# A change to a kernel

A Trainium2 kernel in raw Bass. Each change is traced through the code before it is run; then its result is given, and at the end why.

## The inputs

From the reference program:

~~~python
kernel_name = 'mk_audio_tower_d2_tok_audfeat768_r4_bfa199'
~~~

The reference program's inputs, by name, type and shape:

~~~text
x: float32 [16, 256, 192]
L0_tok_Wqkv: float32 [192, 576]
L0_tok_bqkv: float32 [576]
L0_tok_Wproj: float32 [192, 192]
L0_tok_bproj: float32 [192]
L0_attn_W_qkv: float32 [192, 576]
L0_attn_W_proj: float32 [192, 192]
L0_attn_b_proj: float32 [192]
L0_attn_gamma: float32 [192]
L0_attn_beta: float32 [192]
L0_attn_random_features: float32 [64, 16]
L0_ffn_Wg: float32 [3, 192]
L0_ffn_W1: float32 [3, 192, 768]
L0_ffn_b1: float32 [3, 768]
L0_ffn_W2: float32 [3, 768, 192]
L0_ffn_b2: float32 [3, 192]
L1_attn_A: float32 [192, 16]
L1_attn_W_delta: float32 [192, 192]
L1_attn_delta_bias: float32 [192]
L1_attn_W_B: float32 [3072, 192]
L1_attn_W_C: float32 [3072, 192]
L1_ffn_W1: float32 [128, 192]
L1_ffn_b1: float32 [128]
L1_ffn_W2: float32 [192, 128]
L1_ffn_b2: float32 [192]
L1_ffn_Wo: float32 [192, 192]
L1_ffn_bo: float32 [192]
L1_ffn_gamma: float32 [192]
L1_ffn_beta: float32 [192]
~~~

## The kernel

This version passes the check below. Parts that the changes do not touch are left out, as marked.

~~~python
from contextlib import ExitStack
import concourse.bass as bass
from concourse import mybir
fp32 = mybir.dt.float32
fp16 = mybir.dt.float16
i32 = mybir.dt.int32
ALU = mybir.AluOpType
ACT = mybir.ActivationFunctionType
AX = mybir.AxisListType
NB, NRAW, C = 16, 256, 192
P = 128
CR = C - P
W, NQ = 2, 64
T = W * NQ
H, D = 12, 16
HP = H // 2
VC = 2 * D + 1
M = 64
E, F = 3, 768
FT = F // P
N = 16
I = 128
GB = 4
G = NB // GB
GT = GB * T
# ... lines 26 to 32 left out
A_Q, A_V, A_P = 3 * C, 3 * C + 6 * P, 3 * C + 6 * P + C
STG = 1280
SC = STG // P
NCH = 2 + E + NS // SC
# ... lines 37 to 40 left out
        self.sem, self.per = sem, per
def wait(e, signal, g, k):
    assert 1 <= k <= signal.per, k
    e.wait_ge(signal.sem, g * signal.per + k)
def again(e, signal, g, k, back=1):
# ... lines 46 to 48 left out
def tower(nc, x_t, w_att0, w_att1, w_exp, b_exp, w_scan, tproj_in, tbq_in, tbv_in, rows_in, rf_in, wg_in, w2_in, b2_in,
          a_in, dbias_in, fw1_in, fw2_in, fwo_in, fb_in, out):
    ctx = ExitStack()
    with ctx:
        def sb(name, shape, dt=fp32):
            return ctx.enter_context(nc.sbuf_tensor(name, shape, dt))
        def once(name):
            return ctx.enter_context(nc.semaphore(name))
        def signal(name, per):
            return Signal(ctx.enter_context(nc.semaphore(name)), per)
# ... lines 59 to 63 left out
        pairmask = sb("pairmask", [P, 2, D + 1])
        feat = sb("feat", [P, 4, M])
        featrow = sb("featrow", [P, M])
        tbq_a, tbq_r = sb("tbq_a", [P, 2]), sb("tbq_r", [CR, 2])
        tbv = sb("tbv", [HP * D, 2])
        tproj = sb("tproj", [HP * D, 2, C])
# ... lines 70 to 72 left out
        wg_a, wg_r = sb("wg_a", [P, E]), sb("wg_r", [CR, E])
        w1_h, w1_l = sb("w1_h", [P, E * F], fp16), sb("w1_l", [P, E * F], fp16)
        w1_d = sb("w1_d", [P, E * F], fp16)
        w1_e = sb("w1_e", [P, E * F], fp16)
        b2_row = sb("b2_row", [1, E * C])
        w2 = sb("w2", [P, E * FT * C])
# ... lines 79 to 87 left out
        x_h, x_l = sb("x_h", [P, 2, GT], fp16), sb("x_l", [P, 2, GT], fp16)
        x_d = sb("x_d", [P, 2, GT], fp16)
        x_e = sb("x_e", [P, 2, GT], fp16)
        s_x, s_dt = sb("s_x", [P, 2, GT]), sb("s_dt", [P, 2, GT])
        xn = sb("xn", [P, GB, C + CR])
# ... lines 93 to 97 left out
        t_v = sb("t_v", [P, 2, W * HP, VC])
        p_v = sb("p_v", [P, GB, H, D + 1])
        def carve(arena, layout):
            at, views = 0, []
            for rows_, *dims in layout:
                n = 1
                for d in dims:
                    n *= d
                v = arena[0:rows_, at:at + n]
                if len(dims) == 2:
                    v = v.rearrange("p (a b) -> p a b", b=dims[1])
                elif len(dims) == 3:
                    v = v.rearrange("p (a b c) -> p a b c", b=dims[1], c=dims[2])
                views.append(v)
                at += n
            return views
        t_qa, t_ka = sb("t_qa", [P, W, P]), sb("t_ka", [P, W, P])
        t_qr, t_kr = sb("t_qr", [CR, W, P]), sb("t_kr", [CR, W, P])
        t_qx, t_qxr = t_qa[:, :, 0:NQ], t_qr[:, :, 0:NQ]
        t_qm, t_qmr = sb("t_qm", [P, W, 8, NQ]), sb("t_qmr", [CR, W, 4, NQ])
# ... lines 118 to 127 stand in the diff
        m_l, m_ls, m_e, m_eq = (sb(f"m_{n}", [P, GB, E]) for n in ("l", "ls", "e", "eq"))
        m_mx, m_sum, m_w = sb("m_mx", [P, GB]), sb("m_sum", [P, GB]), sb("m_w", [P, GB])
        m_t = sb("m_t", [P, 2, GB])
        m_idx = sb("m_idx", [P, GB], i32)
        NA_, NW, NH = 3, 3, 3
        scan_arena = sb("scan_arena", [P, (NA_ + NW + NH + 2) * GT])
        s_a, s_w, s_h, s_acc = carve(scan_arena, [(P, NA_, GT), (P, NW, GT), (P, NH, GT), (P, 2, GT)])
        stage, = carve(scan_arena, [(P, 2, 2, STG)])
        rows, fwoT_a, fwoT_r, fw2_a, fw2_r, tbv_b, fb2_a, fb2_r, fb2_ab, fb2_rb, b_stage = carve(arena, [
            (1, ROWS, C), (P, C), (CR, C), (P, I), (CR, I), (HP * D, 2, P), (P, 1), (CR, 1), (P, P), (CR, P), (P, 2, F)])
        k_xa, k_xr, f_h, k_xn = carve(scan_arena, [(P, GT), (CR, GT), (I, GT), (P, GB, C)])
# ... lines 139 to 141 left out
        ps = ctx.enter_context(nc.psum_tensor("ps", [P, 8, 512], fp32))
        def bank(n, rows_=P, a=0, b=512):
            return ps[0:rows_, n, a:b]
# ... lines 145 to 158 left out
                                    signal("t_exp", 3 * GB))
        t_pT, t_pTa, t_pTd = signal("t_pT", 3 * GB), signal("t_pTa", 2 * GB), signal("t_pTd", GB)
        t_ops, t_rden, t_on = signal("t_ops", GB), signal("t_rden", GB), signal("t_on", 2 * GB)
        t_oT, t_oTs, t_y, t_h = signal("t_oT", GB), signal("t_oTs", GB), signal("t_y", GB), signal("t_h", GB)
        gT = signal("gT", 4)
        g_hi, g_lo = signal("g_hi", 8), signal("g_lo", 8)
# ... lines 165 to 172 stand in the diff
                                             signal("m_st", 9), signal("m_ex", 1))
        m_up, m_act, m_dn, m_res = signal("m_up", GB), signal("m_act", 2 * GB), signal("m_dn", GB), signal("m_res", GB)
        s_xc, s_dps, s_zs = signal("s_xc", 2), signal("s_dps", 2), signal("s_zs", 2)
        s_abs, s_exp, s_ln, s_dlt = signal("s_abs", 1), signal("s_exp", 1), signal("s_ln", 1), signal("s_dlt", 1)
        s_as, s_ws, s_wxs, s_a0 = signal("s_as", NT), signal("s_ws", NT), signal("s_wxs", NT), signal("s_a0", NT)
        s_bps, s_cps = signal("s_bps", NT), signal("s_cps", NT)
# ... lines 179 to 183 left out
        f_up, f_rl, f_dn, f_b = signal("f_up", 1), signal("f_rl", 1), signal("f_dn", 2), signal("f_b", 2)
        f_g, f_be, f_out, o_out = signal("f_g", 1), signal("f_be", 1), signal("f_out", 1), signal("o_out", 16)
        CHUNKS = [[(0, j) for j in range(4)], [(1, j) for j in range(4)], [(0, 4), (0, 5), (1, 4), (1, 5)]]
        S_BANK = (1, 2, 1)
        T_BANK = (2, 1, 2)
        ROT = (5, 3, 4)
# ... lines 190 to 197 stand in the diff
            return ((0, 1) if g >= G - 2 and i % 2 else (6, 7))[c]
        def program(attention, middle, scan, setup=None):
# ... lines 200 to 217 stand in the diff
            landed[c % 2] += 16 * (3 if 2 <= c < 2 + E else 1)
            D_STAGE.append(landed[c % 2])
        def chunk_tiles(c):
            if c < 2:
                r = slice(0, A_Q) if c == 0 else slice(A_Q, AW)
                return aw_h[:, r], aw_l[:, r], aw_d[:, r], WS
            if c < 2 + E:
                r = slice(F * (c - 2), F * (c - 1))
                return w1_h[:, r], w1_l[:, r], w1_d[:, r], ES
            r = slice(SC * (c - 2 - E), SC * (c - 1 - E))
# ... lines 228 to 231 left out
        def _(e):
            def load_chunk(c):
                if c >= 2:
                    e.wait_ge(c_hi[c - 2], 2 if c - 2 not in range(2, 2 + E) else 5)
                    e.wait_ge(c_lo[c - 2], 2 if c - 2 not in range(2, 2 + E) else 3)
                if c < 2:
                    src = (w_att0, w_att1)[c]
                elif c < 2 + E:
                    src = w_exp[c - 2, :, :, :]
                else:
                    src = w_scan[c - 2 - E, :, :, :]
                n = src.shape[-1]
                e.dma_start(stage[:, c % 2, :, 0:n], src if c >= 2 else src[:, :, :]).then_inc(d_stage[c % 2], 16)
                if 2 <= c < 2 + E:
# ... lines 246 to 285 left out
            for b, c in enumerate(range(7, NCH)):
# ... lines 287 to 305 left out
        def _(e):
            tt = e.tensor_tensor
# ... lines 308 to 316 left out
            e.affine_select(out=headmask[:, :], in_=headmask[:, :], compare_op=ALU.is_ge, fill=0.0, base=0,
                            pattern=[[-D, 8]], channel_multiplier=1).then_inc(c_mask, 1)
            e.affine_select(out=pairmask[:, :, :], in_=pairmask[:, :, :], compare_op=ALU.is_ge, fill=0.0, base=0,
                            pattern=[[-M, 2], [0, D + 1]], channel_multiplier=1).then_inc(c_mask, 1)
            e.wait_ge(c_mask, 5)
            e.affine_select(out=headmask[:, :], in_=headmask[:, :], compare_op=ALU.is_ge, fill=0.0, base=D - 1,
                            pattern=[[D, 8]], channel_multiplier=-1).then_inc(c_mask, 1)
            e.affine_select(out=pairmask[:, :, :], in_=pairmask[:, :, :], compare_op=ALU.is_ge, fill=0.0, base=M - 1,
                            pattern=[[M, 2], [0, D + 1]], channel_multiplier=-1).then_inc(c_mask, 1)
            e.wait_ge(c_mask, 7)
            tt(halfmask[:, :], headmask[:, 0:4], headmask[:, 4:8], ALU.add).then_inc(c_mask, 1)
            e.memset(minus_half[:, :], -0.5).then_inc(c_mem, 1)
            e.memset(t_v[:, :, :, 2 * D:VC], 1.0).then_inc(c_mem, 1)
            e.memset(p_v[:, :, :, D:D + 1], 1.0).then_inc(c_mem, 1)
            e.wait_ge(c_mem, 6)
            def split_x(g, b):
# ... lines 333 to 340 left out
                tt(tx_l[:, n, :], x_raw[:, 0, :], tx_h[:, n, 0, :], ALU.subtract).then_inc(x_lo.sem, 1)
                tt(tx_e[:, n, :], x_raw[0:CR, 1, :], tx_h[0:CR, n, 1, :], ALU.subtract).then_inc(x_lo.sem, 1)
            def queries(g, b):
# ... lines 344 to 346 left out
                tt(t_qm[:, :, :, :], t_qx[:, :, :].unsqueeze(2).to_broadcast([P, W, 8, NQ]),
                   headmask[:, :].unsqueeze(1).unsqueeze(3).to_broadcast([P, W, 8, NQ]), ALU.mult).then_inc(t_qmask.sem, 1)
                wait(e, t_qmax, g, 2 * b + 2)
                tt(t_qmr[:, :, :, :], t_qxr[:, :, :].unsqueeze(2).to_broadcast([CR, W, 4, NQ]),
                   headmask[0:CR, 0:4].unsqueeze(1).unsqueeze(3).to_broadcast([CR, W, 4, NQ]), ALU.mult).then_inc(t_qmask.sem, 1)
            def rstd(g, k):
                wait(e, ln_aggr, g, GB * (k + 1))
                e.tensor_scalar(ln_ve[:, :], ln_mv[:, :, 1], EPS, None, ALU.add).then_inc(ln_eps.sem, 1)
                wait(e, ln_eps, g, k + 1)
                tt(ln_rs[:, :], ln_ve[:, :], minus_half[:, :], ALU.pow).then_inc(ln_rstd.sem, 1)
            def duplicate(g, k, n):
                wait(e, ln_norm, g, GB * (k + 1))
                e.tensor_copy(xn[:, :, C:C + CR], xn[:, :, P:C]).then_inc(ln_dup.sem, 1)
            def bcast(row):
                return bc[:, row, :].unsqueeze(1).to_broadcast([P, GB, C])
            def attention(g):
                if g == 0:
                    split_x(g, 0)
                split_x(g, 1)
                yield
                yield
                queries(g, 0)
                yield
                for b in range(GB):
                    if b + 2 < GB:
                        split_x(g, b + 2)
                    yield
                    yield
                    yield
                    yield
                    if b + 1 < GB:
                        queries(g, b + 1)
                    yield
                    yield
                    yield
                if g + 1 < G:
                    split_x(g + 1, 0)
                yield
                yield
            def middle(g):
                rstd(g, 0)
                yield
                duplicate(g, 0, 0)
                yield
                for _ in range(7):
                    yield
                wait(e, p_fq, g, HP)
                if g == 0:
                    e.wait_ge(c_bcs, 5)
                tt(p_xb[:, :, :], xn[:, :, 0:C], bcast(R_AB), ALU.add).then_inc(p_xbs.sem, 1)
# ... lines 397 to 403 stand in the diff
                yield
                yield
                yield
                rstd(g, 1)
                yield
                yield
                yield
                rstd(g, 2)
                yield
                duplicate(g, 2, 1)
                yield
                for _ in range(7):
                    yield
                rstd(g, 3)
                yield
                duplicate(g, 3, 2)
                yield
                for _ in range(3):
                    yield
            def add_product(g, k):
# ... lines 424 to 431 left out
                else:
                    tt(s_acc[:, half, :], s_acc[:, half, :], s_h[:, k % NH, :], ALU.add).then_inc(s_sum.sem, 1)
            def weigh(g, i):
# ... lines 435 to 437 left out
                tt(s_w[:, i % NW, :], s_w[:, i % NW, :], s_x[:, i // N1, :], ALU.mult).then_inc(s_wxs.sem, 1)
                e.memset(s_a[:, i % NA_, :].rearrange("p (b t) -> p b t", t=T)[:, :, 0:1], 0.0).then_inc(s_a0.sem, 1)
            def scan_step(g, slot):
# ... lines 441 to 450 left out
                elif tail in (1, 6):
                    k = int(tail == 6)
                    wait(e, kn_aggr, g, GB * (k + 1))
                    e.tensor_scalar(kn_ve[:, :], kn_mv[:, :, 1], EPS, None, ALU.add).then_inc(kn_eps.sem, 1)
                    wait(e, kn_eps, g, k + 1)
                    tt(kn_rs[:, :], kn_ve[:, :], minus_half[:, :], ALU.pow).then_inc(kn_rstd.sem, 1)
                elif tail == 4:
                    wait(e, kn_norm, g, GB)
                    tt(h[:, g % 3, :, :], h[:, g % 3, :, :], bcast(R_FBETA), ALU.add).then_inc(f_be.sem, 1)
            def scan(g):
                for slot in range(S_SEGS):
                    scan_step(g, slot)
                    yield
            program(attention, middle, scan)
        @block.scalar
        def _(e):
            act = e.activation
            def split_chunk(c):
                w_hi, _, w_d, scale = chunk_tiles(c)
# ... lines 470 to 473 left out
                if 2 <= c < 2 + E:
# ... lines 475 to 479 left out
            def evac_qk(g, b, dst_q, dst_k, ps_bank, r, bias, done, made):
# ... lines 481 to 484 left out
                for j, dst in enumerate((dst_q, dst_k)):
                    act(dst[:, :, :].rearrange("p w t -> p (w t)"), bank(ps_bank, r, 256 * j, 256 * j + 256), ACT.Identity,
                        bias=bias[:, j:j + 1], scale=1 / WS).then_inc(done.sem, 1)
            def evac_v(g, b):
# ... lines 489 to 493 left out
                act(t_v[:, b % 2, :, 0:2 * D], bank(0, P, 0, W * C).rearrange("p (n d) -> p n d", d=2 * D), ACT.Copy,
                    scale=1 / WS).then_inc(t_vs.sem, 1)
            def hi_parts(g, n):
                q = g % 2
                wait(e, gT, g, n + 1)
                act(x_h[:, q, :], bank(3), ACT.Copy).then_inc(g_hi.sem, 1)
                act(x_d[:, q, :], bank(4), ACT.Copy).then_inc(g_hi.sem, 1)
            def attention(g):
                def exp_chunk(b, c):
                    wait(e, t_sub, g, 3 * b + c + 1)
                    act(t_p[:, 4 * c:4 * c + 4, :], t_p[:, 4 * c:4 * c + 4, :], ACT.Exp, scale=D ** -0.5).then_inc(t_exp.sem, 1)
                def keep_transposed(b, c):
                    wait(e, t_pT, g, 3 * b + c + 1)
                    act(t_p[:, 4 * c:4 * c + 4, :].rearrange("p a b -> p (a b)"), bank(T_BANK[c]), ACT.Copy).then_inc(t_pTa.sem, 1)
                if g == 0:
                    e.wait_ge(d_tok, 16 * 4)
                    e.wait_ge(c_mem, 6)
                evac_qk(g, 0, t_qa, t_ka, 0, P, tbq_a, t_ea, t_qka)
                yield
                evac_qk(g, 0, t_qr, t_kr, 0, CR, tbq_r, t_er, t_qkr)
                yield
                evac_v(g, 0)
                yield
                for b in range(GB):
                    yield
                    exp_chunk(b, 0)
                    yield
                    exp_chunk(b, 1)
                    yield
                    exp_chunk(b, 2)
                    keep_transposed(b, 0)
                    if b + 1 < GB:
                        evac_qk(g, b + 1, t_qa, t_ka, 0, P, tbq_a, t_ea, t_qka)
                    yield
                    if b + 1 < GB:
                        evac_qk(g, b + 1, t_qr, t_kr, 0, CR, tbq_r, t_er, t_qkr)
                    keep_transposed(b, 1)
                    yield
                    if b + 1 < GB:
                        evac_v(g, b + 1)
                    yield
                    yield
                yield
                yield
            def middle(g):
# ... lines 539 to 542 left out
                for half in range(2):
                    for j in range(3 * half, 3 * half + 3):
                        wait(e, p_qk, g, j + 1)
                        act(p_f[64:P, j, :], ps[64:P, ROT[j % 3], :], ACT.Square, scale=1 / WS).then_inc(p_sq.sem, 1)
                    yield
                for j in range(2):
                    wait(e, p_vps, g, j + 1)
                    act(p_v[:, 2 * j:2 * j + 2, :, 0:D],
                        bank(ROT[j], P, 0, 2 * C).rearrange("p (b n d) -> p b n d", b=2, n=H), ACT.Copy,
                        scale=1 / WS).then_inc(p_vs.sem, 1)
                yield
                for j in range(HP):
                    wait(e, p_fq, g, j + 1)
# ... lines 556 to 569 stand in the diff
                    yield
                hi_parts(g, 2)
                yield
                wait(e, m_st, g, 3)
                act(m_e[:, :, :], m_ls[:, :, :], ACT.Exp).then_inc(m_ex.sem, 1)
                yield
# ... lines 576 to 591 left out
                act(s_u[:, :, :], s_u[:, :, :], ACT.Exp, scale=-1.0).then_inc(s_exp.sem, 1)
# ... lines 593 to 595 left out
            def scan_exp(g, i):
# ... lines 597 to 600 left out
                act(s_a[:, i % NA_, :], s_dt[:, i // N1, :], ACT.Exp, scale=a_all[:, i:i + 1]).then_inc(s_as.sem, 1)
# ... lines 602 to 629 left out
            def scan(g):
                for slot in range(S_SEGS):
                    scan_step(g, slot)
                    yield
            def setup(s):
                for c in SETUP[s]:
                    split_chunk(c)
                    yield
            split_chunk(0)
            program(attention, middle, scan, setup)
        @block.tensor
        def _(e):
            mm, tr = nc.tensor.matmul, nc.tensor.transpose
# ... lines 643 to 648 left out
            mm(bank(5, P, 0, C), one, rows[0:1, R_TPROJ, :], start=True, stop=False)
            for s in range(2):
                mm(bank(5, P, 0, C), tbv_b[:, s, :], tproj[:, s, :], start=False, stop=s == 1)
            mm(bank(5, P, C, 2 * C), one, rows[0:1, R_AB, :], start=True, stop=True)
            for n in (0, 1):
                mm(bank(6, P, C * n, C * n + C), one, rows[0:1, 2 + n, :], start=True, stop=True)
                mm(bank(7, P, C * n, C * n + C), one, rows[0:1, 5 + n, :], start=True, stop=True)
            mm(bank(4, P, 0, C), one, rows[0:1, R_FBO, :], start=True, stop=False)
            mm(bank(4, P, 0, C), fb2_ab[:, :], fwoT_a[:, :], start=False, stop=False)
            mm(bank(4, P, 0, C), fb2_rb[:, :], fwoT_r[:, :], start=False, stop=True)
            mm(bank(4, P, C, 2 * C), fw2_a[:, :], fwoT_a[:, :], start=True, stop=False)
            mm(bank(4, P, C, 2 * C), fw2_r[:, :], fwoT_r[:, :], start=False, stop=True).then_inc(c_bcast, 1)
            def split_mm(o, a, b):
                mm(o, a[0], b[0], start=True, stop=False)
                mm(o, a[0], b[1], start=False, stop=False)
                mm(o, a[1], b[0], start=False, stop=False)
                mm(o, a[2], b[2], start=False, stop=False)
                return mm(o, a[3], b[3], start=False, stop=True)
# ... lines 667 to 687 left out
            def values(g, b):
                wait(e, t_er, g, 2 * b + 2)
                for w in range(W):
                    last = split_mm(bank(0, P, C * w, C * w + C), raw_x(b, P * w, P), weights(2 * C, C))
                last.then_inc(t_vps.sem, 1)
            def out_transposed(g, b):
                wait(e, t_on, g, 2 * b + 2)
                for w in range(W):
                    last = tr(bank(0, HP * D, P * w, P * w + P), t_o[:, HP * w:HP * w + HP, :].rearrange("p a b -> p (a b)"), ident[:, :])
                last.then_inc(t_oT.sem, 1)
            def out_projected(g, b):
                wait(e, t_oTs, g, b + 1)
                for s in range(2):
                    last = mm(bank(0, P, 0, C), t_ot[:, s, :, :], tproj[:, s, :], start=s == 0, stop=s == 1)
                last.then_inc(t_y.sem, 1)
            def scores(g, b, c):
# ... lines 704 to 714 left out
                for k, (w, j) in enumerate(CHUNKS[c]):
                    o = bank(S_BANK[c], P, P * k, P * k + P)
                    if j < 4:
                        last = mm(o, t_qm[:, w, 2 * j:2 * j + 2, :], t_ka[:, w, :], start=True, stop=True)
                    else:
                        last = mm(o, t_qmr[:, w, 2 * j - 8:2 * j - 6, :], t_kr[:, w, :], start=True, stop=True)
                last.then_inc(t_s.sem, 1)
            def weights_transposed(g, b, c):
# ... lines 723 to 727 left out
                for k in range(4):
                    last = tr(bank(T_BANK[c], P, P * k, P * k + P), t_p[:, 4 * c + k, :], ident[:, :])
                last.then_inc(t_pT.sem, 1)
            def weighted_values(g, b):
# ... lines 732 to 734 left out
                for c in range(3):
# ... lines 736 to 739 left out
                    for k, (w, j) in enumerate(CHUNKS[c]):
                        n = w * HP + j
                        last = mm(bank(0, P, VC * n, VC * n + VC), t_p[:, 4 * c + k, :], t_v[:, b % 2, n, :], start=True, stop=True)
                last.then_inc(t_ops.sem, 1)
            def to_channels(src):
                for b in range(GB):
                    tr(bank(3, P, T * b, T * b + T), src[:, b, 0:P], ident[:, :])
                for b in range(GB):
                    last = tr(bank(4, P, T * b, T * b + T), src[:, b, P:C + CR], ident[:, :])
                return last
            def attention(g):
                if g == 0:
                    e.wait_ge(c_lo[0], 2)
                    e.wait_ge(c_hi[0], 2)
                    e.wait_ge(c_bcs, 5)
                queries_keys_a(g, 0)
                yield
                queries_keys_r(g, 0)
                yield
                values(g, 0)
                yield
                for b in range(GB):
                    scores(g, b, 0)
                    scores(g, b, 1)
                    if b:
                        out_transposed(g, b - 1)
                    yield
                    scores(g, b, 2)
                    yield
                    if b:
                        out_projected(g, b - 1)
                    weights_transposed(g, b, 0)
                    yield
                    if b + 1 < GB:
                        queries_keys_a(g, b + 1)
                    weights_transposed(g, b, 1)
                    yield
                    if b + 1 < GB:
                        queries_keys_r(g, b + 1)
                    weights_transposed(g, b, 2)
                    yield
                    if b + 1 < GB:
                        values(g, b + 1)
                    yield
                    weighted_values(g, b)
                    yield
                out_transposed(g, GB - 1)
                yield
                out_projected(g, GB - 1)
                yield
            def middle(g):
# ... lines 791 to 799 left out
                to_channels(xn).then_inc(gT.sem, 1)
# ... lines 801 to 803 left out
                if g == 0:
                    for c in range(1, 2 + E):
# ... lines 806 to 809 left out
                def qk_tile(j):
# ... lines 811 to 813 left out
                    split_mm(bank(ROT[j % 3]), weights(A_Q + P * j, P), group_x(q, 0, GT)).then_inc(p_qk.sem, 1)
# ... lines 815 to 820 left out
                for b in range(GB):
# ... lines 822 to 824 left out
                    last = split_mm(bank(ROT[b // 2], P, C * (b % 2), C * (b % 2) + C), group_x(q, T * b, T), weights(A_V, C))
                    if b % 2:
                        last.then_inc(p_vps.sem, 1)
                yield
                for j in range(HP):
# ... lines 830 to 836 left out
                    mm(bank(ROT[(j + 2) % 3]), feat[:, 2 * (j % 2):2 * (j % 2) + 2, :], p_f[:, j // 2, :], start=True,
                       stop=True).then_inc(p_fq.sem, 1)
                    if j % 2:
                        yield
                def features_k(b):
                    if b:
                        wait(e, p_ek, g, b)
                    else:
                        wait(e, p_eq, g, HP)
                    for j in range(3):
                        last = mm(bank(3 + j // 2, P, 256 * (j % 2), 256 * (j % 2) + 256), p_f[:, 3 + j, T * b:T * b + T],
                                  feat[:, :, :], start=True, stop=True)
                    last.then_inc(p_fk.sem, 1)
                features_k(0)
                yield
                for b in range(GB):
# ... lines 853 to 859 stand in the diff
                    last.then_inc(p_kvp.sem, 1)
# ... lines 861 to 872 stand in the diff
                yield
                wait(e, g_hi, g, 4)
                wait(e, g_lo, g, 4)
                for b in range(GB):
                    last = split_mm(bank(ROT[b // 2], P, C * (b % 2), C * (b % 2) + C), group_x(q, T * b, T), weights(A_P, C))
                    if b % 2:
                        last.then_inc(p_pr.sem, 1)
                for _ in range(6):
                    yield
                wait(e, ln_dup, g, 2)
                to_channels(xn).then_inc(gT.sem, 1)
                yield
                wait(e, m_prod, g, 2)
                wait(e, g_hi, g, 6)
                wait(e, g_lo, g, 6)
                mm(bank(5, P, 0, GB * E), ones[:, :], m_pa[:, :, :], start=True, stop=False)
                mm(bank(5, P, 0, GB * E), ones[0:CR, :], m_pr[:, :, :], start=False, stop=True).then_inc(m_log.sem, 1)
                yield
# ... lines 891 to 898 stand in the diff
                        at = bass.ds(chosen[b] * F + P * f, P)
                        last = split_mm(bank(3 + f // 4, P, P * (f % 4), P * (f % 4) + P),
                                        (w1_h[:, at], w1_l[:, at], w1_d[:, at], w1_e[:, at]), group_x(q, T * b, T, P))
                    last.then_inc(m_up.sem, 1)
                def down(b):
                    wait(e, m_act, g, 2 * (b + 1))
# ... lines 905 to 907 left out
                    for f in range(FT):
                        mm(o, m_h[:, b % 2, P * f:P * f + P], w2[:, bass.ds(chosen[b] * (FT * C) + C * f, C)],
                           start=f == 0, stop=False)
                    mm(o, one, b2_row[0:1, bass.ds(chosen[b] * C, C)], start=False, stop=True).then_inc(m_dn.sem, 1)
# ... lines 912 to 922 left out
                to_channels(xn).then_inc(gT.sem, 1)
# ... lines 924 to 934 left out
            def scan_product(o, n, q):
                return split_mm(o, (sw_h[:, n, :], sw_l[:, n, :], sw_d[:, n, :], sw_d[0:CR, n, :]), group_x(q, 0, GT))
            def scan_b(g, i):
# ... lines 938 to 943 left out
                elif i == 0:
                    again(e, f_b, g, 2)
                    again(e, f_rl, g, 1)
                    if g == 0:
                        e.wait_ge(c_bcs, 5)
                        for c in range(2 + E, NCH):
# ... lines 950 to 960 left out
            def scan_step(g, slot):
# ... lines 962 to 970 left out
                elif tail == 0:
                    wait(e, s_sum, g, NT)
                    wait(e, s_pr, g, NT)
                    for b in range(GB):
                        o, c = C * (b % 2), slice(T * b, T * b + T)
                        tr(bank(6 + b // 2, P, o, o + P), s_acc[:, 0, c], ident[:, :])
                        last = mm(bank(6 + b // 2, P, o + P, o + C), s_acc[:, 1, c], fold[:, :], start=True, stop=True)
                        if b % 2:
                            last.then_inc(s_yT.sem, 1)
                elif tail == 3:
                    wait(e, kn_norm, g, GB)
                    for b in range(GB):
                        tr(bank(6, P, T * b, T * b + T), k_xn[:, b, 0:P], ident[:, :])
                    for b in range(GB):
                        last = tr(bank(7, CR, T * b, T * b + T), k_xn[:, b, P:C], ident[:, :])
                    last.then_inc(kT.sem, 1)
                elif tail == 4:
                    wait(e, kTa, g, 1)
                    wait(e, kTr, g, 1)
                    mm(bank(6), fw1_a[:, :], k_xa[:, :], start=True, stop=False)
                    mm(bank(6), fw1_r[:, :], k_xr[:, :], start=False, stop=True).then_inc(f_up.sem, 1)
                elif tail == 5:
                    wait(e, f_rl, g, 1)
                    for b in range(GB):
                        last = mm(bank((7, 6)[b // 2], P, C * (b % 2), C * (b % 2) + C), f_h[:, T * b:T * b + T], fw21[:, :],
                                  start=True, stop=True)
                        if b % 2:
                            last.then_inc(f_dn.sem, 1)
            def scan(g):
                for slot in range(S_SEGS):
                    scan_step(g, slot)
                    yield
            program(attention, middle, scan)
        @block.vector
        def _(e):
            tt, ts, stt = e.tensor_tensor, e.tensor_scalar, e.scalar_tensor_tensor
# ... lines 1007 to 1012 left out
            tt(tbv_b[:, :, :], tbv[:, :].unsqueeze(2).to_broadcast([HP * D, 2, P]),
               ones[0:HP * D, :].unsqueeze(1).to_broadcast([HP * D, 2, P]), ALU.mult).then_inc(c_cols, 1)
            ts(fb2_ab[:, :], ones[:, :], fb2_a[:, 0:1], None, ALU.mult).then_inc(c_cols, 1)
            ts(fb2_rb[:, :], ones[0:CR, :], fb2_r[:, 0:1], None, ALU.mult).then_inc(c_cols, 1)
            e.wait_ge(c_ident, 2)
            tt(fold[:, :], ident[:, 0:CR], ident[:, CR:P], ALU.add).then_inc(c_ra, 1)
# ... lines 1019 to 1021 left out
            ts(ra_all[:, :], a_all[:, :], WS, None, ALU.mult).then_inc(c_ra, 1)
            tt(feat[:, :, :], featrow[:, :].unsqueeze(1).to_broadcast([P, 4, M]),
               halfmask[:, :].unsqueeze(2).to_broadcast([P, 4, M]), ALU.mult).then_inc(c_feat, 1)
            e.wait_ge(c_ra, 2)
            e.reciprocal(ra_all[:, :], ra_all[:, :]).then_inc(c_ra, 1)
# ... lines 1027 to 1034 left out
            def split_chunk(c):
# ... lines 1036 to 1038 left out
                e.wait_ge(c_hi[c], 2 if not 2 <= c < 2 + E else 5)
                stt(out=w_lo, in0=stage[:, c % 2, 0, 0:n], scalar=scale, in1=w_hi, op0=ALU.mult, op1=ALU.subtract).then_inc(c_lo[c], 1)
                stt(out=w_d[64:P], in0=stage[64:P, c % 2, 1, 0:n], scalar=scale, in1=w_d[64:P], op0=ALU.mult,
                    op1=ALU.subtract).then_inc(c_lo[c], 1)
                if 2 <= c < 2 + E:
                    r = slice(F * (c - 2), F * (c - 1))
                    stt(out=w1_e[96:97, r], in0=b_stage[96:97, c % 2, :], scalar=scale, in1=w1_e[96:97, r],
                        op0=ALU.mult, op1=ALU.subtract).then_inc(c_lo[c], 1)
# ... lines 1047 to 1053 left out
            def ln_apply(g, k, dst, src, mv, rs, aggr, rstd, norm):
                wait(e, aggr, g, GB * (k + 1))
                wait(e, rstd, g, k + 1)
                for b in range(GB):
                    ts(dst[:, b, 0:C], src[:, b, :], mv[:, b, 0:1], rs[:, b:b + 1], ALU.subtract, ALU.mult).then_inc(norm.sem, 1)
            def moments(g, k, src, ready):
                ln_moments(g, k, src, ln_st, ln_mv, ln_stats, ln_aggr, ready)
            def apply(g, k, src):
                ln_apply(g, k, xn, src, ln_mv, ln_rs, ln_aggr, ln_rstd, ln_norm)
            def lo_parts(g, n):
                q = g % 2
                wait(e, g_hi, g, 2 * n + 2)
                tt(x_l[:, q, :], bank(3), x_h[:, q, :], ALU.subtract).then_inc(g_lo.sem, 1)
                tt(x_e[0:CR, q, :], bank(4, CR), x_d[0:CR, q, :], ALU.subtract).then_inc(g_lo.sem, 1)
            def query_max(g, b):
                wait(e, t_ea, g, 2 * b + 2)
                tt(t_qx[:, :, :], t_qa[:, :, 0:NQ], t_qa[:, :, NQ:P], ALU.max).then_inc(t_qmax.sem, 1)
                wait(e, t_er, g, 2 * b + 2)
                tt(t_qxr[:, :, :], t_qr[:, :, 0:NQ], t_qr[:, :, NQ:P], ALU.max).then_inc(t_qmax.sem, 1)
            def transposed_out(g, b):
                wait(e, t_oT, g, b + 1)
                e.tensor_copy(t_ot[:, :, :, :].rearrange("p s w q -> p w s q"),
                              bank(0, HP * D, 0, W * P).rearrange("p (w s q) -> p w s q", w=W, s=2)).then_inc(t_oTs.sem, 1)
            def pooled(g, b):
# ... lines 1078 to 1080 left out
                tt(h[:, g % 3, b, :], bank(0, P, 0, C), bc[:, R_TPROJ, :], ALU.add).then_inc(t_h.sem, 1)
            def attention(g):
                def less_max(b, c):
# ... lines 1084 to 1091 left out
                    tt(t_p[:, r, :], chunk, t_mx[:, r].unsqueeze(2).to_broadcast([P, 4, P]), ALU.subtract).then_inc(t_sub.sem, 1)
# ... lines 1093 to 1096 left out
                for b in range(GB):
# ... lines 1098 to 1115 left out
                    o = bank(0, P, 0, W * HP * VC).rearrange("p (n c) -> p n c", c=VC)
                    e.reciprocal(t_rd[:, :], o[:, :, 2 * D]).then_inc(t_rden.sem, 1)
# ... lines 1118 to 1120 left out
                    for s in range(2):
                        r = slice(64 * s, 64 * s + 64)
                        tt(t_o[r, :, :], o[r, :, D * s:D * s + D], t_rd[r, :].unsqueeze(2).to_broadcast([64, W * HP, D]),
                           ALU.mult).then_inc(t_on.sem, 1)
# ... lines 1125 to 1129 left out
            def middle(g):
# ... lines 1131 to 1138 left out
                for half in range(2):
                    for j in range(3 * half, 3 * half + 3):
                        wait(e, p_qk, g, j + 1)
                        ts(p_f[0:64, j, :], ps[0:64, ROT[j % 3], :], 1 / WS, None, ALU.mult).then_inc(p_cp.sem, 1)
                    yield
                for _ in range(5):
# ... lines 1145 to 1168 stand in the diff
                for j in range(2):
                    wait(e, p_pr, g, j + 1)
                    stt(out=p_y[:, 2 * j:2 * j + 2, :], in0=bank(ROT[j], P, 0, 2 * C).rearrange("p (b c) -> p b c", b=2),
                        scalar=1 / WS, in1=p_xb[:, 2 * j:2 * j + 2, :], op0=ALU.mult, op1=ALU.add).then_inc(p_ys.sem, 1)
                yield
                moments(g, 1, p_y, lambda b: wait(e, p_ys, g, b // 2 + 1))
# ... lines 1175 to 1178 left out
                tt(p_y[:, :, :], xn[:, :, 0:C], bc[:, R_AG, :].unsqueeze(1).to_broadcast([P, GB, C]), ALU.mult).then_inc(p_g.sem, 1)
                wait(e, p_g, g, 1)
                wait(e, p_be, g, 1)
                tt(hg, hg, p_y[:, :, :], ALU.add).then_inc(p_h.sem, 1)
# ... lines 1183 to 1193 left out
                for o, a, wg, r in ((m_pa, m_ma, wg_a, P), (m_pr, m_mr, wg_r, CR)):
                    tt(o[:, :, :], a[:, :].unsqueeze(2).to_broadcast([r, GB, E]), wg[:, :].unsqueeze(1).to_broadcast([r, GB, E]),
                       ALU.mult).then_inc(m_prod.sem, 1)
# ... lines 1197 to 1199 left out
                ts(m_l[:, :, :], bank(5, P, 0, GB * E).rearrange("p (b x) -> p b x", b=GB), 1.0 / T, None, ALU.mult).then_inc(m_st.sem, 1)
# ... lines 1201 to 1203 left out
                tt(m_ls[:, :, :], m_l[:, :, :], m_mx[:, :].unsqueeze(2).to_broadcast([P, GB, E]), ALU.subtract).then_inc(m_st.sem, 1)
                wait(e, m_st, g, 3)
                ts(m_eq[:, :, :], m_ls[:, :, :], 0.0, None, ALU.is_equal).then_inc(m_st.sem, 1)
                wait(e, m_st, g, 4)
                ts(m_t[:, 0, :], m_eq[:, :, 0], -1.0, 1.0, ALU.mult, ALU.add).then_inc(m_st.sem, 1)
                ts(m_t[:, 1, :], m_eq[:, :, 1], -1.0, 2.0, ALU.mult, ALU.add).then_inc(m_st.sem, 1)
                wait(e, m_st, g, 6)
                tt(m_idx[:, :], m_t[:, 0, :], m_t[:, 1, :], ALU.mult).then_inc(m_st.sem, 1)
# ... lines 1212 to 1215 left out
                e.reciprocal(m_w[:, :], m_sum[:, :]).then_inc(m_st.sem, 1)
                yield
                for b in range(GB):
                    wait(e, m_st, g, 9)
                    wait(e, m_dn, g, b + 1)
                    stt(out=h[:, g % 3, b, :], in0=bank(5, P, 0, C), scalar=m_w[:, b:b + 1], in1=h[:, g % 3, b, :],
                        op0=ALU.mult, op1=ALU.add).then_inc(m_res.sem, 1)
# ... lines 1223 to 1233 left out
                for s in range(2):
                    wait(e, s_dps, g, s + 1)
                    ts(s_z[:, s, :], bank((5, 3)[s]), 1.0 / WS, dbias[:, s:s + 1], ALU.mult, ALU.add).then_inc(s_zs.sem, 1)
# ... lines 1237 to 1240 left out
                stt(out=s_dt[:, :, :], in0=s_z[:, :, :], scalar=0.0, in1=s_u[:, :, :], op0=ALU.max, op1=ALU.add).then_inc(s_dlt.sem, 1)
                yield
            def tile_bx(g, i):
# ... lines 1244 to 1246 left out
                stt(out=w, in0=bank(scan_bank(g, i, 0)), scalar=ra_all[:, i:i + 1], in1=w, op0=ALU.mult, op1=ALU.mult).then_inc(s_bx.sem, 1)
            def tile_scan(g, i):
# ... lines 1249 to 1254 left out
                e.tensor_tensor_scan(s_h[:, i % NH, :], s_a[:, i % NA_, :], s_w[:, i % NW, :], 0.0, ALU.mult, ALU.add).then_inc(s_hs.sem, 1)
            def tile_product(g, k):
# ... lines 1257 to 1259 left out
                stt(out=st, in0=bank(scan_bank(g, k, 1)), scalar=1.0 / WS, in1=st, op0=ALU.mult, op1=ALU.mult).then_inc(s_pr.sem, 1)
            def scan_step(g, slot):
# ... lines 1262 to 1269 left out
                elif tail == 0:
                    for j in range(2):
                        wait(e, s_yT, g, j + 1)
                        tt(hg[:, 2 * j:2 * j + 2, :], hg[:, 2 * j:2 * j + 2, :],
                           bank(6 + j, P, 0, 2 * C).rearrange("p (b c) -> p b c", b=2), ALU.add).then_inc(s_res.sem, 1)
# ... lines 1275 to 1281 left out
                elif tail == 5:
                    for j in range(2):
                        wait(e, f_dn, g, j + 1)
                        tt(k_y[:, 2 * j:2 * j + 2, :], bank((7, 6)[j], P, 0, 2 * C).rearrange("p (b c) -> p b c", b=2),
                           bc[:, R_FBO, :].unsqueeze(1).to_broadcast([P, 2, C]), ALU.add).then_inc(f_b.sem, 1)
# ... lines 1287 to 1290 left out
                elif tail == 8:
                    wait(e, kn_norm, g, 2 * GB)
                    tt(k_y[:, :, :], k_xn[:, :, :], bc[:, R_FG, :].unsqueeze(1).to_broadcast([P, GB, C]), ALU.mult).then_inc(f_g.sem, 1)
                    wait(e, f_g, g, 1)
                    wait(e, f_be, g, 1)
                    tt(k_y[:, :, :], hg, k_y[:, :, :], ALU.add).then_inc(f_out.sem, 1)
            def scan(g):
                for slot in range(S_SEGS):
                    scan_step(g, slot)
                    yield
            def setup(s):
                for c in SETUP[s]:
                    split_chunk(c)
                    yield
            split_chunk(0)
            program(attention, middle, scan, setup)
def kernel(**inputs):
# ... lines 1308 to 1352 left out
    for name, v in ins.items():
        v = np.ascontiguousarray(v)
        arrays[f"in_{name}_dram"] = v
        args.append(nc.dram_tensor(f"in_{name}_dram", v.shape, _mybir.dt.from_np(v.dtype), kind="ExternalInput").ap())
    args.append(nc.dram_tensor("out_0_dram", (NB, T, C), _mybir.dt.float32, kind="ExternalOutput").ap())
# ... lines 1358 to 1360 left out
~~~

## The check

Each version is built for the chip and then run in the instruction-level simulator with its race detector on. The run must end, and the outputs must be finite and agree with the reference within bounds. A version can fail by a data race, a semaphore race, a deadlock, NaN or inf, wrong values, a read of memory that it has not written, or a refusal by the build. The simulator fills memory that was never written with NaN and refuses most reads of bytes that still belong to an earlier tile.

## Change 1, to the kernel above

~~~diff
--- before.py
+++ after.py
@@ -118,10 +118,13 @@
         t_mx, t_rd = sb("t_mx", [P, W * HP]), sb("t_rd", [P, W * HP])
         t_p = sb("t_p", [P, W * HP, P])
         t_o, t_ot = sb("t_o", [P, W * HP, D]), sb("t_ot", [HP * D, 2, W, NQ])
-        arena = sb("arena", [P, (6 + HP) * GT + 2 * H * M + 2 * (HP * 2 * (D + 1) + 2 * H)])
-        p_f, p_qp, p_kp, p_kv, p_n, p_r = carve(arena, [
-            (P, 6, GT), (P, HP, GT), (P, 2, H * M), (P, 2, HP, 2 * (D + 1)), (P, 2, H), (P, 2, H)])
+        KV = HP * 2 * (D + 1)
+        arena = sb("arena", [P, (6 + HP) * GT + 2 * H * M + 2 * KV + 2 * GB * H])
+        p_f, p_qp, p_kp, p_kv1, p_n, p_r = carve(arena, [
+            (P, 6, GT), (P, HP, GT), (P, 2, H * M), (P, 2, HP, 2 * (D + 1)), (P, GB, H), (P, GB, H)])
+        p_kv0, = carve(arena, [(P, 2, HP, 2 * (D + 1))])
         p_y, p_xb = carve(arena, [(P, GB, C), (P, GB, C)])
+        p_kv = [p_kv0[:, 0, :, :], p_kv0[:, 1, :, :], p_kv1[:, 0, :, :], p_kv1[:, 1, :, :]]
         m_h, s_z, s_u = carve(arena, [(P, 2, F), (P, 2, GT), (P, 2, GT)])
         m_ma, m_mr = sb("m_ma", [P, GB]), sb("m_mr", [CR, GB])
         m_pa, m_pr = sb("m_pa", [P, GB, E]), sb("m_pr", [CR, GB, E])
@@ -165,8 +168,8 @@
         p_qk, p_sq, p_cp = signal("p_qk", 6), signal("p_sq", 6), signal("p_cp", 6)
         p_vps, p_vs, p_xbs = signal("p_vps", 2), signal("p_vs", 2), signal("p_xbs", 1)
         p_fq, p_eq, p_fk, p_ek = signal("p_fq", HP), signal("p_eq", HP), signal("p_fk", GB), signal("p_ek", GB)
-        p_kvp, p_kvs, p_num = signal("p_kvp", GB), signal("p_kvs", GB), signal("p_num", GB)
-        p_den, p_rec, p_att, p_dup = signal("p_den", GB), signal("p_rec", GB), signal("p_att", GB), signal("p_dup", 1)
+        p_kvp, p_kvs, p_num = signal("p_kvp", GB), signal("p_kvs", GB), signal("p_num", 2)
+        p_den, p_rec, p_att, p_dup = signal("p_den", 1), signal("p_rec", 1), signal("p_att", GB), signal("p_dup", 1)
         p_pr, p_ys, p_g, p_be, p_h = (signal("p_pr", 2), signal("p_ys", 2), signal("p_g", 1), signal("p_be", 1),
                                       signal("p_h", 1))
         m_mean, m_prod, m_log, m_st, m_ex = (signal("m_mean", 2), signal("m_prod", 2), signal("m_log", 1),
@@ -190,8 +193,9 @@
         TAIL = 9
         S_SEGS = 2 * NT + TAIL
         T_TIMES = [3, 2, 2] + GB * [3, 3, 3, 3, 3, 3, 3] + [2, 2]
-        M_TIMES = ([3, 4, 5] + [4, 5, 3, 2, 2, 2, 2] + 2 * GB * [3] + [5, 4] + [3, 2, 3, 3, 3]
+        M_TIMES = ([3, 4, 5] + [4, 5, 3, 2, 2, 2, 2] + GB * [4] + [5] + [5, 4] + [3, 2, 3, 3, 3]
                    + [6, 3, 6] + GB * [5] + [4, 3, 6, 3, 6])
+        T_LEAD, M_LEAD, S_LEAD = 0, 4, 10
         S_TIMES = 2 * NT * [1.3] + [3, 4, 2, 3, 4, 4, 3, 2, 3]
         SETUP = (range(1, 7), range(7, NCH))
         def scan_bank(g, i, c):
@@ -200,18 +204,18 @@
             for s in range(G + 2):
                 threads = []
                 if s < G:
-                    threads.append((attention(s), T_TIMES))
+                    threads.append((attention(s), T_TIMES, T_LEAD))
                 if 0 <= s - 1 < G:
-                    threads.append((middle(s - 1), M_TIMES))
+                    threads.append((middle(s - 1), M_TIMES, M_LEAD))
                 if s >= 2:
-                    threads.append((scan(s - 2), S_TIMES))
+                    threads.append((scan(s - 2), S_TIMES, S_LEAD))
                 if setup and s < 2:
-                    threads.append((setup(s), len(SETUP[s]) * [1]))
-                order = sorted((sum(times[:k]) / sum(times), t, k) for t, (_, times) in enumerate(threads)
+                    threads.append((setup(s), len(SETUP[s]) * [1], 0))
+                order = sorted(((lead + sum(times[:k])) / (lead + sum(times)), t, k) for t, (_, times, lead) in enumerate(threads)
                                for k in range(len(times)))
                 for _, t, _ in order:
                     next(threads[t][0])
-                for thread, _ in threads:
+                for thread, _, _ in threads:
                     assert next(thread, "end") == "end"
         D_STAGE, landed = [], [0, 0]
         for c in range(NCH):
@@ -397,7 +401,7 @@
                 wait(e, t_h, g, GB)
                 hg = h[:, g % 3, :, :]
                 tt(hg, hg, bcast(R_ABETA), ALU.add).then_inc(p_be.sem, 1)
-                for _ in range(8):
+                for _ in range(5):
                     yield
                 wait(e, p_att, g, GB)
                 e.tensor_copy(xn[:, :, C:C + CR], xn[:, :, P:C]).then_inc(p_dup.sem, 1)
@@ -556,14 +560,14 @@
                     act(p_qp[:, j, :], bank(ROT[(j + 2) % 3]), ACT.Exp).then_inc(p_eq.sem, 1)
                     if j % 2:
                         yield
-                for k in range(9):
-                    if k % 2 == 0 and k < 8 or k == 0:
-                        b = k // 2
-                        wait(e, p_fk, g, b + 1)
-                        if b >= 2:
-                            wait(e, p_kvp, g, b - 1)
-                        act(p_kp[:, b % 2, :], ps[:, 3:5, :].rearrange("p a b -> p (a b)")[:, 0:H * M], ACT.Exp).then_inc(p_ek.sem, 1)
-                    yield
+                for b in range(GB):
+                    wait(e, p_fk, g, b + 1)
+                    if b >= 2:
+                        wait(e, p_kvp, g, b - 1)
+                    act(p_kp[:, b % 2, :], ps[:, 3:5, :].rearrange("p a b -> p (a b)")[:, 0:H * M], ACT.Exp).then_inc(p_ek.sem, 1)
+                    yield
+                yield
+                yield
                 hi_parts(g, 1)
                 yield
                 for _ in range(6):
@@ -853,7 +857,7 @@
                     wait(e, p_ek, g, b + 1)
                     wait(e, p_vs, g, 2)
                     if b:
-                        wait(e, p_att, g, b)
+                        wait(e, p_kvs, g, b)
                     for j in range(HP):
                         last = mm(bank(5, P, 34 * j, 34 * j + 34), p_kp[:, b % 2, P * j:P * j + P],
                                   p_v[:, b, 2 * j:2 * j + 2, :], start=True, stop=True)
@@ -861,12 +865,15 @@
                     if b + 1 < GB:
                         features_k(b + 1)
                     yield
-                    wait(e, p_kvs, g, b + 1)
+                wait(e, p_kvs, g, GB)
+                wait(e, p_ek, g, GB)
+                for b in range(GB):
                     for j in range(HP):
-                        last = mm(bank(5, P, 256 + 34 * j, 256 + 34 * j + 34), p_qp[:, j, T * b:T * b + T],
-                                  p_kv[:, b % 2, j, :], start=True, stop=True)
-                    last.then_inc(p_num.sem, 1)
-                    yield
+                        o = 256 * (b % 2) + 34 * j
+                        last = mm(bank(3 + b // 2, P, o, o + 34), p_qp[:, j, T * b:T * b + T], p_kv[b][:, j, :], start=True, stop=True)
+                    if b % 2:
+                        last.then_inc(p_num.sem, 1)
+                yield
                 wait(e, p_dup, g, 1)
                 wait(e, p_ek, g, GB)
                 to_channels(xn).then_inc(gT.sem, 1)
@@ -891,8 +898,9 @@
                 wait(e, m_st, g, 7)
                 if g == 0:
                     e.wait_ge(d_moe, 16 * 4)
-                chosen = [e.value_load(m_idx[0:1, b:b + 1], min_val=0, max_val=E - 1) for b in range(GB)]
+                chosen = []
                 def up(b):
+                    chosen.append(e.value_load(m_idx[0:1, b:b + 1], min_val=0, max_val=E - 1))
                     if b:
                         wait(e, m_act, g, 2 * b)
                     for f in range(FT):
@@ -1145,24 +1153,25 @@
                     yield
                 for b in range(GB):
                     wait(e, p_kvp, g, b + 1)
-                    if b >= 2:
-                        wait(e, p_num, g, b - 1)
-                    tt(p_kv[:, b % 2, :, :], bank(5, P, 0, 204).rearrange("p (j c) -> p j c", c=34),
+                    if b == 0:
+                        wait(e, p_fq, g, HP)
+                    tt(p_kv[b], bank(5, P, 0, KV).rearrange("p (j c) -> p j c", c=34),
                        pairmask[:, :, :].rearrange("p a b -> p (a b)").unsqueeze(1).to_broadcast([P, HP, 34]),
                        ALU.mult).then_inc(p_kvs.sem, 1)
                     yield
-                    wait(e, p_num, g, b + 1)
-                    num = bank(5, P, 256, 460).rearrange("p (n c) -> p n c", c=D + 1)
-                    ts(p_n[:, b % 2, :], num[:, :, D], M * 1e-6, None, ALU.add).then_inc(p_den.sem, 1)
-                    wait(e, p_den, g, b + 1)
-                    e.reciprocal(p_r[:, b % 2, :], p_n[:, b % 2, :]).then_inc(p_rec.sem, 1)
-                    wait(e, p_rec, g, b + 1)
-                    if b == 0:
-                        wait(e, p_xbs, g, 1)
-                        wait(e, gT, g, 1)
-                    tt(xn[:, b, 0:C].rearrange("p (n d) -> p n d", n=H), num[:, :, 0:D],
-                       p_r[:, b % 2, :].unsqueeze(2).to_broadcast([P, H, D]), ALU.mult).then_inc(p_att.sem, 1)
-                    yield
+                wait(e, p_num, g, 2)
+                num = (ps[:, 3:5, :].rearrange("p a (b c) -> p (a b) c", c=256)[:, :, 0:KV]
+                       .rearrange("p b (n c) -> p b n c", c=D + 1))
+                ts(p_n[:, :, :], num[:, :, :, D], M * 1e-6, None, ALU.add).then_inc(p_den.sem, 1)
+                wait(e, p_den, g, 1)
+                e.reciprocal(p_r[:, :, :], p_n[:, :, :]).then_inc(p_rec.sem, 1)
+                wait(e, p_rec, g, 1)
+                wait(e, p_xbs, g, 1)
+                wait(e, gT, g, 1)
+                for b in range(GB):
+                    tt(xn[:, b, 0:C].rearrange("p (n d) -> p n d", n=H), num[:, b, :, 0:D],
+                       p_r[:, b, :].unsqueeze(2).to_broadcast([P, H, D]), ALU.mult).then_inc(p_att.sem, 1)
+                yield
                 lo_parts(g, 1)
                 yield
                 wait(e, p_xbs, g, 1)
~~~

### Trace

1. The hunks in order.
- H1: `KV` = 6·2·17 = 204. `arena` grows, `p_n`/`p_r` become [P,4,12]. New `p_kv0` is carved from arena offset 0, and `p_kv` is a list of four views.
- H2: `p_num` per 4→2; `p_den`, `p_rec` per 4→1.
- H3: `M_TIMES` gets `GB*[4]+[5]` in place of 8 entries; lead constants added.
- H4: `program` sorts segments with a lead per thread.
- H5: GpSimd middle yields 8→5.
- H6: ScalarE `p_kp` exp loop is 4 trips plus 2 yields.
- H7: TensorE kv matmul into bank 5 waits on `p_kvs` instead of `p_att`.
- H8: numerator matmuls move after the loop, into banks 3 and 4.
- H9: `value_load` moves into `up(b)`.
- H10: VectorE writes `p_kv[b]`; denominators are batched from banks 3 and 4.

2. Segment counts. `M_TIMES` loses 3 entries (8→5). GpSimd goes 8→5. ScalarE goes 9→4+2=6. TensorE goes 2·4=8→4+1=5. VectorE goes 8→4+1=5. All four drop by 3, so `assert next(thread, "end") == "end"` holds.

3. Arena layout, in fp32 elements per partition. `p_f` is 0..3072, `p_qp` 3072..6144, `p_kp` 6144..7680, `p_kv1` 7680..8088, `p_n` 8088..8136, `p_r` 8136..8184. The size is 6144+1536+408+96 = 8184, which fits exactly. The old size was 8136, so growth is 192 bytes. `p_kv0` is 0..408, inside `p_f[:,0,:]` (0..512), inside `p_y` (0..768) and `m_h` slot 0. `p_xb` is 768..1536 and is clear of it.

4. Can the write of `p_kv[0]`, `p_kv[1]` overtake readers of `p_f[:,0,:]`? The feature matmuls read `p_f[:, j // 2, :]`, slot 0 for j=0,1, and increment `p_fq`. VectorE has `if b == 0: wait(e, p_fq, g, HP)`, which closes the read side for b=0, and b=1 follows on the same queue. `features_k` reads slots 3..5 only (1536..3072). The earlier writers (`p_cp`, `p_sq`) precede the feature matmuls through waits in lines 830 to 836, which are left out.

5. Who writes `p_kv[b]` before its first read? VectorE writes each [P,6,34] view and increments `p_kvs`; TensorE has `wait(e, p_kvs, g, GB)` before the numerators. Shapes agree: `bank(5, P, 0, KV)` as [P,6,34]. Later `p_y` overwrites 0..768 on VectorE after `wait(e, p_num, g, 2)`, so all numerator reads are complete by then.

6. Bank 5. Trip b=0 writes columns 0..204. VectorE waits `p_kvp` ≥ b+1, reads, and increments `p_kvs`. Trips 1..3 wait `p_kvs` ≥ b. The old numerator region at 256..460 is gone, so dropping the `p_att` wait frees nothing live. The projection writes `ROT[0]`=5 after `p_kvs` ≥ 4. `p_kp[b%2]` reuse keeps `wait(e, p_kvp, g, b - 1)`.

7. Banks 3 and 4. The last ScalarE reader is the exp for b=3, and `wait(e, p_ek, g, GB)` precedes the numerators. The offsets are b=0: bank 3, 0..204; b=1: bank 3, 256..460; b=2: bank 4, 0..204; b=3: bank 4, 256..460. Each matmul has `start=True, stop=True`; the Trainium skill (PSUM — Partial Sum Buffer) states that such a flag clears bits, not data. `p_num` rises at b=1 and b=3, equal to per 2; matmuls complete in program order per the Trainium skill (TensorE: Matmul & The Clock Gate). VectorE reads only after `wait(e, p_num, g, 2)`. `num` is [P,4,12,17], with `(a b)` = 2·a+b matching `b // 2`, `b % 2`; only written columns are read. Each instruction takes one PSUM input. `to_channels(xn)` overwrites banks 3 and 4 after `wait(e, p_dup, g, 1)`, and `p_dup` follows `wait(e, p_att, g, GB)`. `p_den` and `p_rec` rise once each, `p_att` four times. The `xn` writes keep `p_xbs` and `gT` waits.

8. Can the new interleave close a cycle? All four compute engines use one sorted order of attention, middle and scan segments. A wait on a signal from an earlier or equal segment, with no cycle inside that segment, cannot block for ever. Within the middle thread: TensorE segment b waits `p_ek` b+1 (ScalarE segment b) and `p_kvs` b (segment b−1). ScalarE segment b waits `p_fk` b+1, issued in TensorE segment b−1. The fifth segment chains `p_kvs` 4 → `p_num` 2 → `p_att` 4, and `p_dup` follows. The risk lies in cross-thread waits whose producer moves later in the order.

9. Order fractions. Sums: T = 7+84+4 = 95. M = 12+20+16+5+9+14+15+20+22 = 133, formerly 136. S = 2.6·NT+28; `NT` is defined in omitted lines. The middle thread now starts at 4/137 = 0.029, and the scan thread at 10/(10+S). Attention segment 1 at 3/95 = 0.032 still follows middle segment 0, as before. Middle segment 1 sits at 7/137 = 0.051 against attention segment 2 at 5/95 = 0.053, so that order is kept too. The scan thread moves later relative to both.

10. Memory shared between threads of one step. Attention(s) uses banks 0, 1, 2; middle(s−1) uses 3, 4, 5; scan(s−2) uses 6, 7. `scan_bank` gives (0,1) only for `g >= G - 2`, i.e. steps 4 and 5, where no attention thread runs. Attention writes `h[:, g % 3]`, the slot of scan(g−3), from the previous step. `x_h[q]`: scan(s−2) and middle(s−1) have opposite parity. The end of middle writes `s_x`, `s_dt`, `s_z`, while scan(s−2) of the same step reads `s_x`, `s_dt`; the middle must wait for the scan's tile phase. Those waits are left out. By position: the tile phase ends at (10+2.6·NT)/(38+2.6·NT), which is 0.60 for NT=12, 0.72 for NT=24 and 0.77 for NT=32. The last middle block `[4,3,6,3,6]` starts at 115/137 = 0.84, so the producer still precedes the consumer.

11. Correction to step 10: for NT=12 the fraction is 41.2/69.2 = 0.595, as stated after rounding; for NT=24 it is 72.4/100.4 = 0.72. For NT=32 it is 93.2/121.2 = 0.77. The margin against 0.84 stands. Setup threads keep lead 0, so their chunks move earlier or stay relative to middle; the calls of the chunk-7+ loads on the sync queue (lines 287 to 305) are left out.

12. `value_load` in `up(b)`. `m_idx` is guarded by `wait(e, m_st, g, 7)` before any `up`. `chosen[b]` exists only if `up` is called for b=0..3 in order and before `down(b)`; `down(b)` waits `m_act` 2(b+1), which needs `up(b)`. The call lines 912 to 922 are left out. Is a late load of `m_idx` overtaken by the next group's write? That write follows `m_log` of g+1, a TensorE matmul issued after these loads on the same queue. The number of loads is unchanged at four per group.

13. Weighing. No printed line gives an unordered access, a count mismatch or an illegal operand. The riskiest new access is the VectorE write of `p_kv[0]` over `p_f[:,0,:]`, closed by `wait(e, p_fq, g, HP)`; next is the numerator write into banks 3 and 4, closed by `wait(e, p_ek, g, GB)`. A deadlock or race from the new leads, through omitted cross-thread waits, stays possible but is not shown. The forecast is a pass.

Verdict before the run: it passes the check (chance of passing: 77 in 100).

### Result

The version passed the check.

## Why change 1 passed

A near version failed with a data race:

~~~text
PsumBankConflict: PSUM bank conflict (core 0): PE WRITE(ps) and the earlier DVE READ(ps) both use PSUM bank 5, partitions 0-31, and nothing orders them: the earlier instruction is DVE instruction #122 and engine PE is only synchronized with DVE instructions through #121.
Prior Instruction I-8858 : DVE TensorTensor wait:S[p_fq]>=6 out=[dt.float32@arena_set:[[8184, 128], [1, 204]]] in=[dt.float32@ps_set+2560:[[4096, 128], [1, 204]], dt.float32@pairmask_set:[[34, 128], [0, 6], [1, 34]]] op=AluOpType.mult  update:S[p_kvs]++1
[cut]
~~~

From that version to this one:

~~~diff
--- before.py
+++ after.py
@@ -857,8 +857,8 @@
                     wait(e, p_ek, g, b + 1)
                     wait(e, p_vs, g, 2)
-                    if b >= 2:
-                        wait(e, p_kvs, g, b - 1)
+                    if b:
+                        wait(e, p_kvs, g, b)
                     for j in range(HP):
-                        last = mm(bank(5, P, 256 * (b % 2) + 34 * j, 256 * (b % 2) + 34 * j + 34), p_kp[:, b % 2, P * j:P * j + P],
+                        last = mm(bank(5, P, 34 * j, 34 * j + 34), p_kp[:, b % 2, P * j:P * j + P],
                                   p_v[:, b, 2 * j:2 * j + 2, :], start=True, stop=True)
                     last.then_inc(p_kvp.sem, 1)
@@ -1156,5 +1156,5 @@
                     if b == 0:
                         wait(e, p_fq, g, HP)
-                    tt(p_kv[b], bank(5, P, 256 * (b % 2), 256 * (b % 2) + KV).rearrange("p (j c) -> p j c", c=34),
+                    tt(p_kv[b], bank(5, P, 0, KV).rearrange("p (j c) -> p j c", c=34),
                        pairmask[:, :, :].rearrange("p a b -> p (a b)").unsqueeze(1).to_broadcast([P, HP, 34]),
                        ALU.mult).then_inc(p_kvs.sem, 1)
~~~

The tightest spot is PSUM bank 5 in the kv loop. TensorE writes columns 0..204 on each trip and VectorE reads them into `p_kv[b]`. The change replaces the old guard `wait(e, p_att, g, b)` with `if b: wait(e, p_kvs, g, b)`, so trip b's matmuls start only after VectorE has read trip b−1.

The near version alternated columns by `256 * (b % 2)` and waited only `if b >= 2`, on `p_kvs` ≥ b−1. Its message names I-8858, the VectorE `TensorTensor` with `wait:S[p_fq]>=6` reading `ps_set+2560` (bank 5, 5·512) for 204 columns: trip b=0 of the first group. The TensorE write is cut from the message, but the diff identifies it: trip b=2 waited on `p_kvs` ≥ 1, which orders it and all later writes after I-8858, and `features_k` writes banks 3 and 4. That leaves trip b=1, at columns 256..460, which had no `p_kvs` wait.

The columns were disjoint, yet the message counts a conflict by bank and partitions 0-31. The Trainium skill (PSUM — Partial Sum Buffer) agrees: two engines on one bank × quadrant collide even at different addresses, so guards go by bank.

The other new accesses are ordered in the code: `wait(e, p_fq, g, HP)` for `p_kv0` over `p_f`, `wait(e, p_ek, g, GB)` and `wait(e, p_num, g, 2)` for banks 3 and 4. A chip run: not run.

The trace in hindsight. Step 6 decided it: "Trips 1..3 wait `p_kvs` ≥ b" is the wait whose weaker form failed in the near version, though step 13 ranked the `p_kv[0]` alias and banks 3 and 4 as riskier and step 6 never stated the per-bank rule. The message's `[[8184, 128]` confirms the arena size of step 3. Steps 4, 8, 10, 11 and 12 rested partly on left-out lines; steps 10 and 11 used guessed values of `NT`. The pass settles, for this simulator run, the doubt over deadlock or race from the new leads and the call order of `up(b)`.

To carry over. When a change moves or double-buffers matmul outputs inside one PSUM bank, or swaps the wait before them, check trip by trip that each TensorE write waits for every earlier VectorE or ScalarE read of that bank × quadrant; disjoint columns do not separate them.
